# A change to a kernel

A Trainium2 kernel in Tile for eight cores. Each change is traced through the code before it is run; then its result is given, and at the end why.

## The inputs

From the reference program:

~~~python
kernel_name = 'mk_xattn_seq_d1_seqx_r4_6f484b'
~~~

The reference program's inputs, by name, type and shape, before any split over the cores:

~~~text
x: bfloat16 [16, 256, 256]
ctx_1024: bfloat16 [16, 256, 256]
L0_xattn_sa_wq: bfloat16 [256, 256]
L0_xattn_sa_bq: bfloat16 [256]
L0_xattn_sa_wk: bfloat16 [256, 256]
L0_xattn_sa_bk: bfloat16 [256]
L0_xattn_sa_wv: bfloat16 [256, 256]
L0_xattn_sa_bv: bfloat16 [256]
L0_xattn_sa_wo: bfloat16 [256, 256]
L0_xattn_sa_bo: bfloat16 [256]
L0_xattn_ca_wq: bfloat16 [256, 256]
L0_xattn_ca_bq: bfloat16 [256]
L0_xattn_ca_wk: bfloat16 [256, 256]
L0_xattn_ca_bk: bfloat16 [256]
L0_xattn_ca_wv: bfloat16 [256, 256]
L0_xattn_ca_bv: bfloat16 [256]
L0_xattn_ca_wo: bfloat16 [256, 256]
L0_xattn_ca_bo: bfloat16 [256]
L0_xattn_ln1_g: bfloat16 [256]
L0_xattn_ln1_b: bfloat16 [256]
L0_xattn_ln2_g: bfloat16 [256]
L0_xattn_ln2_b: bfloat16 [256]
L0_xattn_ln3_g: bfloat16 [256]
L0_xattn_ln3_b: bfloat16 [256]
L0_xattn_router_w: bfloat16 [256, 8]
L0_xattn_router_b: bfloat16 [8]
L0_xattn_e_w1: bfloat16 [8, 256, 1024]
L0_xattn_e_b1: bfloat16 [8, 1024]
L0_xattn_e_w2: bfloat16 [8, 1024, 256]
L0_xattn_e_b2: bfloat16 [8, 256]
~~~

## The kernel

This version passes the check below. Parts that the changes do not touch are left out, as marked.

~~~python
from concourse import bass, mybir
import concourse.tile as tile
from concourse.libnrt import PhysicalAddress, get_dma_mask_from_physical, logical_to_physical_core_id
from concourse.masks import make_identity
F32 = mybir.dt.float32
BF = mybir.dt.bfloat16
F16 = mybir.dt.float16
I32 = mybir.dt.int32
U32 = mybir.dt.uint32
ACT = mybir.ActivationFunctionType
ALU = mybir.AluOpType
AX = mybir.AxisListType
ET = mybir.EngineType
H, HD, D, FF, E = 16, 16, 256, 1024, 8
SHIFT = 20.0
def input_shard_spec():
    c = ("core_a", "core_b", "hbm")
    return {"x": (c, None, None), "ctx_1024": (c, None, None)}
def kernel(tc, ins, outs):
    nc = tc.nc
    P = 128
    NT = 4
    T = NT * P
    NS = 2 * T
    out = outs[0]
    I = lambda n: ins["L0_xattn_" + n]
    import contextlib
    with contextlib.ExitStack() as st:
        cp = st.enter_context(tc.sbuf_pool(name="const", bufs=1))
        wk = st.enter_context(tc.sbuf_pool(name="work", bufs=2))
        aps = contextlib.ExitStack()
        pa = aps.enter_context(tc.psum_pool(name="psa", bufs=2))
        ident = cp.tile([P, P], BF, name="ident")
        make_identity(nc, ident[:])
        ones = cp.tile([P, P], BF, name="ones")
        nc.vector.memset(ones[:], 1.0)
        msk = cp.tile([P, 8], F32, name="msk")
# ... lines 38 to 42 left out
        mhalf = cp.tile([P, 2], F32, name="mhalf")
        nc.vector.memset(mhalf[:], -0.5)
        shiftc = cp.tile([P, 1], F32, name="shiftc")
        nc.vector.memset(shiftc[:], -SHIFT)
        e0 = cp.tile([P, P], BF, name="e0")
        nc.vector.memset(e0[:], 0.0)
        nc.vector.memset(e0[0:1, :], 1.0)
        def load_w(name, eng):
            t = cp.tile([P, 2, D], BF, name="w_" + name)
            eng.dma_start(out=t[:], in_=I(name).rearrange("(a p) f -> p a f", p=P))
            return t
        x_sb = cp.tile([P, NT, D], BF, name="in_x")
        c_sb = cp.tile([P, NT, D], BF, name="in_c")
        xv = ins["x"].rearrange("b (i p) d -> p b i d", p=P)
        cv = ins["ctx_1024"].rearrange("b (i p) d -> p b i d", p=P)
        W = {}
        bc = {}
        def load_bc(n, eng, width=D):
            t = cp.tile([P, width], BF, name="bc_" + n)
            eng.dma_start(out=t[:], in_=I(n)[:].partition_broadcast(P))
            bc[n] = t
        cols0 = cp.tile([4, P], BF, name="cols0")
        colsA = cp.tile([12, P], BF, name="colsA")
        colsB = cp.tile([64, P], BF, name="colsB")
        def load_col(t, j, n, eng):
            eng.dma_start(out=t[2 * j:2 * j + 2, :], in_=I(n).rearrange("(a p) -> a p", p=P))
# ... lines 69 to 91 left out
        rw = cp.tile([P, 2, E], BF, name="rw")
        nc.sync.dma_start(out=rw[:], in_=I("router_w").rearrange("(a p) e -> p a e", p=P))
        b2 = cp.tile([E, D], BF, name="b2")
        nc.sync.dma_start(out=b2[:], in_=I("e_b2")[:, :])
        w1 = [cp.tile([P, 2, FF], BF, name=f"w1_{e}") for e in range(E)]
        w2 = [cp.tile([P, 8, D], BF, name=f"w2_{e}") for e in range(E)]
        st.enter_context(tc.manual_schedule(engines={ET.PE, ET.Activation, ET.DVE, ET.Pool}))
        ident16 = cp.tile([P, P], F16, name="ident16")
        nc.gpsimd.tensor_copy(ident16[:], ident[:])
        tri = cp.tile([P, P], BF, name="tri")
        nc.gpsimd.affine_select(out=tri[:], in_=ones[:], compare_op=ALU.is_gt, fill=0.0,
                                base=0, pattern=[[1, P]], channel_multiplier=-1)
        iota_s = cp.tile([P, T], F16, name="iota_s")
        nc.gpsimd.iota(iota_s[:], pattern=[[1, T]], base=1, channel_multiplier=0,
                       allow_small_or_imprecise_dtypes=True)
        iota_e = cp.tile([P, E], F32, name="iota_e")
        nc.gpsimd.iota(iota_e[:], pattern=[[1, E]], base=0, channel_multiplier=0,
                       allow_small_or_imprecise_dtypes=True)
        sid = cp.tile([P, NS // P], F32, name="sid")
        nc.gpsimd.iota(sid[:], pattern=[[P, NS // P]], base=1, channel_multiplier=1,
                       allow_small_or_imprecise_dtypes=True)
        colS = cp.tile([P, 4], F32, name="colS")
        colA = cp.tile([P, 12], F32, name="colA")
        colB = cp.tile([P, 64], F32, name="colB")
        CB = {"sa_bq": 0, "sa_bk": 2, "ca_bq": 4, "ca_bk": 6, "ln1_g": 8, "ln1_b": 10, "ln2_g": 12, "ln2_b": 14}
        def col(n, g):
            k = CB[n] + g
            return colS[:, k:k + 1] if k < 4 else colA[:, k - 4:k - 3]
        def cols_T(src, n, dst):
            ps = pa.tile([P, n], BF, name="pcol", tag="M")
            nc.tensor.transpose(ps[:], src[:], ident[:n, :n])
            nc.vector.tensor_copy(dst[:], ps[:])
        def pair_T(src, dst, b, act=False):
            ps = pa.tile([P, 2, 2, P], BF, name="tp", tag="M")
            for i in range(2):
                for a in range(2):
                    nc.tensor.transpose(ps[:, a, i, :], src[:, 2 * b + i, a * P:(a + 1) * P], ident[:])
            o = dst[:, :, b * 256:(b + 1) * 256]
            i = ps[:].rearrange("p a i t -> p a (i t)")
            if act:
                nc.scalar.copy(o, i)
            else:
                nc.vector.tensor_copy(o, i)
        def proj_T(wt, srcT, g, tsl, dst, bias, act=False):
            n = tsl.stop - tsl.start
            ps = pa.tile([P, 512], F32, name="pj", tag="M")
            for a in range(2):
                nc.tensor.matmul(ps[:, :n], lhsT=wt[:, a, g * P:(g + 1) * P], rhs=srcT[:, a, tsl],
                                 start=(a == 0), stop=(a == 1))
            if act:
                nc.scalar.activation(dst, ps[:, :n], ACT.Identity, bias=bias)
            else:
                nc.vector.tensor_scalar(out=dst, in0=ps[:, :n], scalar1=bias, scalar2=None, op0=ALU.add)
        def proj_V(wt, srcT, V, bv, b):
            ps = pa.tile([P, 2, D], F32, name="pv", tag="M")
            for i in range(2):
                for a in range(2):
                    nc.tensor.matmul(ps[:, i, :], lhsT=srcT[:, a, (2 * b + i) * P:(2 * b + i + 1) * P],
                                     rhs=wt[:, a, :], start=(a == 0), stop=(a == 1))
            nc.vector.tensor_tensor(out=V[:, 2 * b:2 * b + 2, :, 0:HD],
                                    in0=ps[:].rearrange("p i (h e) -> p i h e", h=H),
                                    in1=bv[:].rearrange("p (h e) -> p h e", h=H).unsqueeze(1).to_broadcast(
                                        [P, 2, H, HD]), op=ALU.add)
        att = contextlib.ExitStack()
        ap_ = att.enter_context(tc.sbuf_pool(name="attn", bufs=1))
        xT = ap_.tile([P, 2, T], BF, name="xT")
        cT = ap_.tile([P, 2, T], BF, name="cT")
        Qs = ap_.tile([P, 2, T], BF, name="Qs")
        Qc = ap_.tile([P, 2, T], BF, name="Qc")
        Kb = [ap_.tile([P, 2, T], BF, name=f"Kb{k}") for k in range(2)]
        Ks = ap_.tile([P, H, T], BF, name="Ks")
        Kc32 = ap_.tile([P, H, T // 2], F32, name="Kc")
        Kc = Kc32[:].bitcast(BF)
        Vs = ap_.tile([P, NT, H, HD + 1], BF, name="Vs")
        Vc = ap_.tile([P, NT, H, HD + 1], BF, name="Vc")
        x1T = ap_.tile([P, 2, T], BF, name="x1T")
        x2 = cp.tile([P, NT, D], BF, name="x2")
        x2T = cp.tile([P, 2, T], BF, name="x2T")
        nc.gpsimd.memset(Vs[:, :, :, HD:HD + 1], 1.0)
        nc.gpsimd.memset(Vc[:, :, :, HD:HD + 1], 1.0)
        nc.gpsimd.memset(Kc32[:], 0.0)
        yst32 = [cp.tile([P, 2, T // 2], F32, name=f"yst{k}") for k in range(3)]
        yst = [t[:].bitcast(BF) for t in yst32]
        def mask_K(K, kb, u):
            for h in (2 * u, 2 * u + 1):
                nc.vector.tensor_scalar(out=K[:, h, :], in0=kb[:, h // 8, :], scalar1=msk[:, h % 8:h % 8 + 1],
                                        scalar2=None, op0=ALU.mult)
        def spread_K():
            v = Kc.rearrange("p (g j) t -> p j g t", j=8)
            for j in range(8):
                r = slice(HD * j, HD * j + HD)
                nc.sync.dma_start(out=v[r, j], in_=Kb[1][r, :, :])
            load_experts()
        def load_experts():
            for e in range(E):
                nc.sync.dma_start(out=w1[e][:], in_=I("e_w1")[e].rearrange("(a p) f -> p a f", p=P))
                nc.sync.dma_start(out=w2[e][:], in_=I("e_w2")[e].rearrange("(a p) d -> p a d", p=P))
        class Post:
            def __init__(self, b, O, wo, bo, res, g, bb, dstT, tail=False, split=False):
                self.__dict__.update(b=b, O=O, wo=wo, bo=bo, res=res, g=g, bb=bb, dstT=dstT, tail=tail, split=split, ps={})
            def norm(self):
                rec = wk.tile([P, 2, H], F32, name="rec")
                nc.vector.reciprocal(rec[:], self.O[:, :, :, HD])
                self.on = wk.tile([P, 2, D], BF, name="on")
                nc.vector.tensor_tensor(out=self.on[:].rearrange("p q (h e) -> p q h e", h=H),
                                        in0=self.O[:, :, :, 0:HD],
                                        in1=rec[:].unsqueeze(3).to_broadcast([P, 2, H, HD]), op=ALU.mult)
            def tr(self):
                self.oT = wk.tile([P, 2, 2, P], BF, name="oT")
                if self.tail:
                    for q in range(2):
                        ps = pa.tile([P, 2, P], BF, name="tp", tag="S")
                        for a in range(2):
                            nc.tensor.transpose(ps[:, a, :], self.on[:, q, a * P:(a + 1) * P], ident[:])
                        (nc.vector.tensor_copy if q else nc.scalar.copy)(self.oT[:, q], ps[:])
                    return
                ps = pa.tile([P, 2, 2, P], BF, name="tp", tag="M")
                for q in range(2):
                    for a in range(2):
                        nc.tensor.transpose(ps[:, q, a, :], self.on[:, q, a * P:(a + 1) * P], ident[:])
                nc.vector.tensor_copy(self.oT[:], ps[:])
            def pre(self, q):
                if q == 0 or self.tail:
                    self.psb = pa.tile([P, 2, D], F32, name="pw", tag="M")
                self.ps[q] = self.psb[:, q, :]
                nc.tensor.matmul(self.ps[q], lhsT=e0[:], rhs=bc[self.bo][:], start=True, stop=False)
                self.res(self.ps[q], 2 * self.b + q)
            def wo_(self):
                for q in range(2):
                    if not self.tail:
                        self.pre(q)
                    for a in range(2):
                        nc.tensor.matmul(self.ps[q], lhsT=self.oT[:, q, a, :], rhs=self.wo[:, a, :],
                                         start=False, stop=(a == 1))
                self.mv = wk.tile([P, 2, 2], F32, name="mv")
                stats = wk.tile([P, 2, 6], F32, name="stats")
                self.rstd = wk.tile([P, 2], F32, name="rstd")
                for q in range(2):
                    nc.vector.bn_stats(stats[:, q, :], self.ps[q])
                for q in range(2):
                    nc.vector.bn_aggr(self.mv[:, q, :], stats[:, q, :])
                nc.vector.tensor_scalar(out=self.rstd[:], in0=self.mv[:, :, 1], scalar1=1e-5, scalar2=None,
                                        op0=ALU.add)
                nc.gpsimd.tensor_tensor(out=self.rstd[:], in0=self.rstd[:], in1=mhalf[:], op=ALU.pow)
            def z_(self):
                self.z = wk.tile([P, 2, D], BF, name="z")
                for q in range(2):
                    nc.vector.tensor_scalar(out=self.z[:, q, :], in0=self.ps[q], scalar1=self.mv[:, q, 0:1],
                                            scalar2=self.rstd[:, q:q + 1], op0=ALU.subtract, op1=ALU.mult)
            def trz(self):
                pss = [pa.tile([P, 2, P], BF, name="tz", tag="S" if self.tail else "M") for a in range(2)]
                for q in range(2):
                    for a in range(2):
                        nc.tensor.transpose(pss[a][:, q, :], self.z[:, q, a * P:(a + 1) * P], ident[:])
                for a in range(2):
                    o = self.dstT[:, a, self.b * 256:(self.b + 1) * 256]
                    i = pss[a][:].rearrange("p q t -> p (q t)")
                    if self.split and a == 0:
                        nc.scalar.activation(o, i, ACT.Identity, bias=col(self.bb, a), scale=col(self.g, a))
                    else:
                        nc.vector.tensor_scalar(out=o, in0=i, scalar1=col(self.g, a), scalar2=col(self.bb, a),
                                                op0=ALU.mult, op1=ALU.add)
        def res_sa(ps, i):
            nc.tensor.matmul(ps, lhsT=ident[:], rhs=x_sb[:, i, :], start=False, stop=False)
        def res_ca(ps, i):
            for a in range(2):
                nc.tensor.matmul(ps[:, a * P:(a + 1) * P], lhsT=x1T[:, a, i * P:(i + 1) * P], rhs=ident[:],
                                 start=False, stop=False)
        def q_ca(b, g):
            sl = slice(b * 256, b * 256 + 256)
            proj_T(W["ca_wq"], x1T, g, sl, Qc[:, g, sl], col("ca_bq", g), act=(b == 0 and g == 0))
        def warm(n):
            ps = pa.tile([P, 512], F32, name="warm", tag="S")
            for _ in range(n):
                nc.tensor.matmul(ps[:], lhsT=ident[:], rhs=w1[0][:, 0, 0:512], start=True, stop=True)
        lg = cp.tile([P, NT, E], F32, name="lg")
        mx = cp.tile([P, NT, 8], F32, name="mx")
        ix = cp.tile([P, NT, 8], U32, name="ix")
        def logits(b):
            plg = pa.tile([P, 2, E], F32, name="plg", tag="M")
            for q in range(2):
                i = 2 * b + q
                for a in range(2):
                    nc.tensor.matmul(plg[:, q, :], lhsT=x2T[:, a, i * P:(i + 1) * P], rhs=rw[:, a, :],
                                     start=(a == 0), stop=(a == 1))
            nc.vector.tensor_tensor(out=lg[:, 2 * b:2 * b + 2], in0=plg[:],
                                    in1=bc["router_b"][:].unsqueeze(1).to_broadcast([P, 2, E]), op=ALU.add)
            for q in range(2):
                nc.vector.max(mx[:, 2 * b + q, :], lg[:, 2 * b + q, :])
            for q in range(2):
                nc.vector.max_index(ix[:, 2 * b + q, :], mx[:, 2 * b + q, :], lg[:, 2 * b + q, :])
        def x2_rows(b, act=False):
            ps = pa.tile([P, 2, 2, P], BF, name="tx", tag="M")
            for q in range(2):
                i = 2 * b + q
                for a in range(2):
                    nc.tensor.transpose(ps[:, q, a, :], x2T[:, a, i * P:(i + 1) * P], ident[:])
            o = x2[:, 2 * b:2 * b + 2, :]
            i = ps[:].rearrange("p q a d -> p q (a d)")
            if act:
                nc.scalar.copy(o, i)
            else:
                nc.vector.tensor_copy(o, i)
        units = []
        for Q, K, V, causal in ((Qs, Ks, Vs, True), (Qc, Kc, Vc, False)):
            for b in range(2):
                for u in range(8):
                    units.append((Q, K, V, causal, b, u))
        NU = len(units)
        pt = {}
        Ot = {}
        def scores(n):
            Q, K, V, causal, b, u = units[n]
            S = pa.tile([P, 2, 512], F32, name="S", tag="S")
            w = 384 if causal else 512
            for j in range(2):
                h = 2 * u + j
                for kt in range(2):
                    q0 = kt * P if causal else 0
                    nq = 256 - q0
                    nc.tensor.matmul(S[:, j, kt * 256:kt * 256 + nq],
                                     lhsT=K[:, h, b * 256 + kt * P: b * 256 + kt * P + P],
                                     rhs=Q[:, h // 8, b * 256 + q0: b * 256 + 256],
                                     start=True, stop=True, skip_group_check=True)
            p = ap_.tile([P, 2, w], BF, name="p", tag="p", bufs=4)
            pt[n] = p
            nc.scalar.activation(p[:], S[:, :, 0:w], ACT.Exp, bias=shiftc[:], scale=0.25)
            if causal:
                pm = p[:].rearrange("p j (c s) -> p j c s", s=P)[:, :, 0:3:2, :]
                nc.gpsimd.affine_select(out=pm, in_=pm, compare_op=ALU.is_ge, fill=0.0, base=0,
                                        pattern=[[0, 2], [0, 2], [1, P]], channel_multiplier=-1)
        def av(n):
            Q, K, V, causal, b, u = units[n]
            if n % 8 == 0:
                Ot[n // 8] = pa.tile([P, 2, 512], F32, name="o", tag="O", bufs=1)
            O = o_view(n // 8)
            p = pt.pop(n)
            for j in range(2):
                h = 2 * u + j
                for qt in range(2):
                    kts = [0] if (causal and qt == 0) else [0, 1]
                    for kt in kts:
                        o0 = kt * 256 + (qt * P if not (causal and kt == 1) else 0)
                        nc.tensor.matmul(O[:, qt, h, :], lhsT=p[:, j, o0:o0 + P], rhs=V[:, 2 * b + kt, h, :],
                                         start=(kt == kts[0]), stop=(kt == kts[-1]))
        def o_view(k):
            return Ot[k][:, :, 0:H * (HD + 1)].rearrange("p q (h e) -> p q h e", h=H)
        full = slice(0, T)
        pair_T(x_sb, xT, 0)
        pair_T(x_sb, xT, 1, act=True)
        cols_T(cols0, 4, colS)
        proj_T(W["sa_wq"], xT, 0, full, Qs[:, 0, :], col("sa_bq", 0))
        proj_T(W["sa_wk"], xT, 0, full, Kb[0][:, 0, :], col("sa_bk", 0), act=True)
        mask_K(Ks, Kb[0], 0)
        proj_T(W["sa_wq"], xT, 1, full, Qs[:, 1, :], col("sa_bq", 1), act=True)
        scores(0)
        mask_K(Ks, Kb[0], 1)
        proj_T(W["sa_wk"], xT, 1, full, Kb[0][:, 1, :], col("sa_bk", 1), act=True)
        scores(1)
        mask_K(Ks, Kb[0], 2)
        mask_K(Ks, Kb[0], 3)
        proj_V(W["sa_wv"], xT, Vs, bc["sa_bv"], 0)
        posts = {}
        def start_post(k):
            b = k % 2
            if k < 2:
                posts[k] = Post(b, o_view(k), W["sa_wo"], "sa_bo", res_sa, "ln1_g", "ln1_b", x1T, split=(k == 0))
            else:
                posts[k] = Post(b, o_view(k), W["ca_wo"], "ca_bo", res_ca, "ln2_g", "ln2_b", x2T, tail=(k == 3), split=(k == 3))
            if k == 3:
                posts[k].pre(0)
                posts[k].pre(1)
            posts[k].norm()
        todo = {n: [] for n in range(NU + 1)}
        def at(n, f, *args, **kw):
            todo[n].append(lambda: f(*args, **kw))
        for u in range(4, 8):
            at(u - 4, mask_K, Ks, Kb[0], u)
        at(0, cols_T, colsA, 12, colA)
        at(1, pair_T, c_sb, cT, 0)
        at(2, pair_T, c_sb, cT, 1)
        at(3, proj_T, W["ca_wk"], cT, 0, full, Kb[1][:, 0, :], col("ca_bk", 0))
        at(4, proj_T, W["ca_wk"], cT, 1, full, Kb[1][:, 1, :], col("ca_bk", 1))
        at(4, spread_K)
        at(5, proj_V, W["sa_wv"], xT, Vs, bc["sa_bv"], 1)
        at(6, proj_V, W["ca_wv"], cT, Vc, bc["ca_bv"], 0)
        at(12, proj_V, W["ca_wv"], cT, Vc, bc["ca_bv"], 1)
        for k in range(3):
            at(16 + k, nc.gpsimd.memset, yst32[k][:], 0.0)
        at(20, cols_T, colsB, 64, colB)
        for k in range(3):
            n0 = 8 * k + 8
            at(n0 + 1, lambda k=k: posts[k].tr())
            at(n0 + 2, lambda k=k: posts[k].wo_())
            at(n0 + 4, lambda k=k: posts[k].z_())
            at(n0 + 5, lambda k=k: posts[k].trz())
            if k < 2:
                todo[n0 + 5] += [(lambda k=k, g=g: q_ca(k, g)) for g in range(2)]
        at(30, x2_rows, 0)
        at(31, logits, 0)
        for n in range(NU):
            if n + 2 < NU:
                scores(n + 2)
            if n >= 1:
                av(n - 1)
                if n % 8 == 0:
                    start_post(n // 8 - 1)
            for f in todo[n]:
                f()
        av(NU - 1)
        start_post(3)
        posts[3].tr()
        posts[3].wo_()
        warm(4)
        posts[3].z_()
        posts[3].trz()
        logits(1)
        x2_rows(1, act=True)
        warm(2)
        att.close()
        rt = st.enter_context(tc.sbuf_pool(name="route", bufs=1, reuse_waits="tile"))
        ixf = rt.tile([P, 2, NT], F32, name="ixf")
        nc.vector.tensor_copy(ixf[:], ix[:, :, 0:2].rearrange("p i k -> p k i"))
        M12 = rt.tile([P, 2, NT, E], BF, name="M12")
        C12 = rt.tile([P, 2, NT, E], BF, name="C12")
        ie_b = iota_e[:].unsqueeze(1).unsqueeze(1).to_broadcast([P, 2, NT, E])
        ix_b = ixf[:].unsqueeze(3).to_broadcast([P, 2, NT, E])
        nc.vector.tensor_tensor(out=M12[:], in0=ie_b, in1=ix_b, op=ALU.is_equal)
        M = rt.tile([P, NT, E], BF, name="M")
        C = rt.tile([P, NT, E], BF, name="C")
        nc.vector.tensor_tensor(out=M[:], in0=M12[:, 0], in1=M12[:, 1], op=ALU.add)
        ex = rt.tile([P, NT, 8], F32, name="ex")
        nc.gpsimd.tensor_tensor(out=ex[:], in0=mx[:], in1=mx[:, :, 0:1].to_broadcast([P, NT, 8]), op=ALU.subtract)
        nc.scalar.activation(ex[:], ex[:], ACT.Exp)
        ptot = pa.tile([P, 2, E], F32, name="ptot", tag="M")
        for i in range(NT):
            nc.tensor.matmul(ptot[:, 0, :], lhsT=ones[:], rhs=M[:, i], start=(i == 0), stop=(i == NT - 1))
        ppos = pa.tile([P, NT, E], F32, name="ppos", tag="M")
        for i in range(NT):
            for j in range(i + 1):
                nc.tensor.matmul(ppos[:, i, :], lhsT=(tri if j == i else ones)[:], rhs=M[:, j, :],
                                 start=(j == 0), stop=(j == i))
        nc.vector.tensor_tensor(out=C12[:], in0=ie_b, in1=ix_b, op=ALU.is_gt)
        toti = rt.tile([1, 2, E], I32, name="toti")
        nc.vector.tensor_scalar(out=toti[:, 0, :], in0=ptot[0:1, 0, :], scalar1=1.0, scalar2=float(T),
                                op0=ALU.max, op1=ALU.min)
        nc.vector.tensor_tensor(out=C[:], in0=C12[:, 0], in1=C12[:, 1], op=ALU.add)
        sme = rt.tile([P, NT], F32, name="sme")
        dp = rt.tile([P, NT], F32, name="dp")
        nc.vector.tensor_reduce(out=sme[:], in_=ex[:], axis=AX.X, op=ALU.add)
        nc.vector.tensor_tensor(out=dp[:], in0=ex[:, :, 1], in1=ex[:, :, 0], op=ALU.subtract)
        p1 = rt.tile([P, NT, E], F32, name="p1")
        nc.vector.scalar_tensor_tensor(out=p1[:], in0=ppos[:], scalar=1.0, in1=M[:],
                                       op0=ALU.add, op1=ALU.mult)
        nc.vector.reciprocal(sme[:], sme[:])
        nc.vector.tensor_tensor(out=dp[:], in0=dp[:], in1=sme[:], op=ALU.mult)
        nc.scalar.activation(dp[:], dp[:], ACT.Exp)
        poff = pa.tile([P, E], F32, name="poff", tag="M")
        for i in range(NT):
            nc.tensor.matmul(poff[:], lhsT=ones[:], rhs=C[:, i], start=(i == 0), stop=(i == NT - 1))
        warm(3)
        tot = rt.tile([P, E], F32, name="tot")
        offi = toti[:, 1, :]
        why = "counts and offsets are clamped on the vector engine before the load"
        def regs(eng, row):
            _, vals = nc.values_load_multi_w_load_instructions(
                toti[0:1, row, :], engines=[eng], min_val=0 if row else 1, max_val=NS if row else T,
                skip_runtime_bounds_check_because=why)
            return vals
# ... lines 461 to 464 left out
        def shape_regs(e):
            r = nc.tensor.shape_register(e)
            nc.tensor.move_shape([r], [[(1, cnt_pe[e])]])
            a = nc.scalar.shape_register(e)
            nc.scalar.move_shape([a], [[(1, cnt_act[e])]])
            v = nc.vector.shape_register(e)
            nc.vector.move_shape([v], [[(1, cnt_dve[e])]])
            shp[e] = (r, a, v)
        NST = NS // P
        yT = rt.tile([P, 2, NS + T], BF, name="yT")
        sel, pd, xg, hT, py = {}, {}, {}, {}, {}
        def open_pp():
            aps.close()
            return st.enter_context(tc.psum_pool(name="psm", bufs=2, reuse_waits="tile"))
        def make_sel(e):
            v = shp[e][2]
            sel[e] = wk.tile([P, NT, T], BF, name="sel", tag="sel", bufs=2)
            for i in range(NT):
                nc.vector.tensor_scalar(out=sel[e][:, i, :].shape_from_register(v),
                                        in0=iota_s[:].shape_from_register(v),
                                        scalar1=p1[:, i, e:e + 1], scalar2=None, op0=ALU.is_equal)
        def disp_mm(e, a, i):
            r = shp[e][0]
            if i == 0:
                pd[e, a] = pp.tile([P, 512], F32, name=f"pd{a}", tag=f"D{a}", bufs=1)
            nc.tensor.matmul(pd[e, a][:].shape_from_register(r), lhsT=x2[:, i, a * P:(a + 1) * P],
                             rhs=sel[e][:, i, :].shape_from_register(r), start=(i == 0), stop=(i == NT - 1))
        def disp_cp(e, a):
            v = shp[e][2]
            xg[e, a] = wk.tile([P, T], BF, name=f"xg{a}", tag=f"xg{a}", bufs=2)
            nc.vector.tensor_copy(xg[e, a][:].shape_from_register(v), pd[e, a][:].shape_from_register(v))
        def l1(e, ft):
            r, a_, _ = shp[e]
            if ft == 0:
                hT[e] = wk.tile([P, 8, T], BF, name="hT", tag="hT", bufs=2)
            ps = pp.tile([P, 512], F32, name="ph", tag="M", bufs=4)
            for a in range(2):
                nc.tensor.matmul(ps[:, :].shape_from_register(r), lhsT=w1[e][:, a, ft * P:(ft + 1) * P],
                                 rhs=xg[e, a][:].shape_from_register(r), start=(a == 0), stop=(a == 1))
            nc.scalar.activation(hT[e][:, ft, :].shape_from_register(a_), ps[:, :].shape_from_register(a_),
                                 ACT.Gelu, bias=colB[:, e * 8 + ft:e * 8 + ft + 1])
        def l2(e, ft):
            r = shp[e][0]
            if ft == 0:
                py[e] = pp.tile([P, 2, 512], F32, name="py", tag="S", bufs=1)
            for a in range(2):
                nc.tensor.matmul(py[e][:, a, :].shape_from_register(r), lhsT=w2[e][:, ft, a * P:(a + 1) * P],
                                 rhs=hT[e][:, ft, :].shape_from_register(r), start=(ft == 0), stop=(ft == 7))
        def y_out(e):
            a_ = shp[e][1]
            for a in range(2):
                nc.scalar.activation(yst[e % 3][:, a, :].shape_from_register(a_),
                                     py[e][:, a, :].shape_from_register(a_), ACT.Copy)
        def y_place(e):
            nc.vector.tensor_copy(yT[:, :, bass.ds(off_last if e == E - 1 else off_dve[e], T)], yst[e % 3])
        Comb = rt.tile([P, NST, T], BF, name="Comb")
        def comb_parts(s, eng):
            c0 = wk.tile([P, 2, T], BF, name="c0", tag="c0" if eng is nc.vector else "c1")
            yield eng.tensor_scalar(out=c0[:], in0=srow[:], scalar1=sid[:, s:s + 1], scalar2=None, op0=ALU.is_equal)
            yield eng.tensor_tensor(out=c0[:], in0=c0[:], in1=wrow[:], op=ALU.mult)
            yield eng.tensor_tensor(out=Comb[:, s, :], in0=c0[:, 0], in1=c0[:, 1], op=ALU.add)
        def row(src, idn, dst, k):
            ps = pp.tile([P, 512], F32, name="prow", tag="M", bufs=4)
            for i in range(NT):
                nc.tensor.matmul(ps[:, i * P:(i + 1) * P], lhsT=src[:, k, i:i + 1].to_broadcast([P, P]),
                                 rhs=idn[:], start=True, stop=True)
            nc.vector.tensor_copy(dst[:, k, :], ps[:])
# ... lines 532 to 550 left out
        wts = rt.tile([P, 2, NT], F32, name="wts")
        wd2 = rt.tile([P, 2, NT, E], F32, name="wd2")
        wd = rt.tile([P, NT, E], BF, name="wd")
        sm = rt.tile([P, 2, NT, E], F32, name="sm")
        slot = rt.tile([P, 2, NT], F32, name="slot")
        wts16 = rt.tile([P, 2, NT], BF, name="wts16")
        slot16 = rt.tile([P, 2, NT], F16, name="slot16")
        srow = rt.tile([P, 2, T], F16, name="srow")
        wrow = rt.tile([P, 2, T], BF, name="wrow")
        wdT = rt.tile([E, NT, P], BF, name="wdT")
        p2 = rt.tile([P, NT, E], F32, name="p2")
        def prep():
            nc.vector.tensor_scalar(out=wts[:, 0], in0=dp[:], scalar1=1.0, scalar2=None, op0=ALU.add)
            nc.vector.reciprocal(wts[:, 0], wts[:, 0])
            nc.vector.tensor_tensor(out=wts[:, 1], in0=dp[:], in1=wts[:, 0], op=ALU.mult)
            nc.vector.tensor_copy(wts16[:], wts[:])
            nc.gpsimd.tensor_tensor(out=p2[:], in0=p1[:], in1=tot[:].unsqueeze(1).to_broadcast([P, NT, E]),
                                    op=ALU.add)
            nc.gpsimd.tensor_tensor(out=sm[:], in0=M12[:], in1=p2[:].unsqueeze(1).to_broadcast([P, 2, NT, E]),
                                    op=ALU.mult)
            nc.gpsimd.tensor_tensor(out=wd2[:], in0=M12[:], in1=wts[:].unsqueeze(3).to_broadcast([P, 2, NT, E]),
                                    op=ALU.mult)
            nc.gpsimd.tensor_tensor(out=wd[:], in0=wd2[:, 0], in1=wd2[:, 1], op=ALU.add)
        def prep2():
            nc.vector.tensor_reduce(out=slot[:], in_=sm[:], axis=AX.X, op=ALU.add)
            nc.vector.tensor_copy(slot16[:], slot[:])
        def prep_wd():
            pwt = pp.tile([E, NT, P], BF, name="pwt", tag="M", bufs=4)
            for i in range(NT):
                nc.tensor.transpose(pwt[:, i, :], wd[:, i, :], ident[:])
            nc.vector.tensor_copy(wdT[:], pwt[:])
        ysb = rt.tile([P, NST, D], BF, name="ysb")
        pc = {}
        def y_rows(s):
            ps = pp.tile([P, 2, P], BF, name="pyt", tag=f"D{s % 2}", bufs=1)
            for a in range(2):
                nc.tensor.transpose(ps[:, a, :], yT[:, a, s * P:(s + 1) * P], ident[:])
            psv = ps[:].rearrange("p a d -> p (a d)")
            if s % 2:
                nc.vector.tensor_copy(ysb[:, s, :], psv)
            else:
                nc.scalar.copy(ysb[:, s, :], psv)
        def combine_head(i):
            pc[i] = pp.tile([P, 512], F32, name="pc", tag="M", bufs=4)[:, :D]
            nc.tensor.matmul(pc[i], lhsT=ident[:], rhs=x2[:, i, :], start=True, stop=False)
            nc.tensor.matmul(pc[i], lhsT=wdT[:, i, :], rhs=b2[:], start=False, stop=False)
        def combine(i, tiles):
            for s in tiles:
                nc.tensor.matmul(pc[i], lhsT=Comb[:, s, i * P:(i + 1) * P], rhs=ysb[:, s, :],
                                 start=False, stop=(s == NST - 1))
# ... lines 601 to 652 left out
        mine = [rt.tile([P, D], BF, name=f"mine{i}") for i in range(NT)]
        every = [rt.tile([P, 8, D], BF, name=f"every{i}") for i in range(NT)]
# ... lines 655 to 658 left out
                def phys(r):
                    return logical_to_physical_core_id(arm.logical - rank + r, arm.node_id_4, trn_type="TRN2")
# ... lines 661 to 671 left out
        with tc.collective(replica_groups=[list(range(8))], shared_outs=[t[:] for t in every], sems=NT) as cc:
            mv3, rs3, tmp3 = {}, {}, {}
            for i in range(NT + 1):
                k = i - 1
                if i < NT:
                    ps = pc[i]
                    combine(i, range(half, NST))
                    st3 = wk.tile([P, 6], F32, name="st3")
                    nc.vector.bn_stats(st3[:], ps)
                    mv3[i] = wk.tile([P, 2], F32, name="mv3")
                    rs3[i] = wk.tile([P, 1], F32, name="rs3")
                    tmp3[i] = wk.tile([P, D], F32, name="tmp3")
# ... lines 684 to 696 left out
~~~

## The check

Each version is built for the chip and then run in the instruction-level simulator with its race detector on. The run must end, and the outputs must be finite and agree with the reference within bounds. A version can fail by a data race, a semaphore race, a deadlock, NaN or inf, wrong values, a read of memory that it has not written, or a refusal by the build. The simulator fills memory that was never written with NaN and refuses most reads of bytes that still belong to an earlier tile. Tile gives a tile its slot at its first write; tiles of one tag take their slots in the order in which the code first writes them, while other ready work may be reordered; a deadlock over slots is found when the kernel is built. The race detector takes semaphore waits and drains, with what follows from them, as order. Queue order serves between TensorE's matmuls and transposes, except in the row-tile case below; on another engine it does not order a compute instruction's write after an earlier compute instruction's read, whatever the distance. It also counts as data races, when nothing orders them, two engines on one PSUM bank and 32-partition quadrant, reads included; two matmuls from different row tiles of one tiling mode into one bank and quadrant; and two Pool instructions in which different Q7 cores both read or both write the same 16 partitions, the cores being counted from each operand's start partition. A wait on an engine's compute instruction covers its earlier compute instructions. Most reads of SBUF or PSUM bytes last written under another tensor's name are refused, padding included.

## Change 1, to the kernel above

~~~diff
--- before.py
+++ after.py
@@ -172,10 +172,9 @@
         nc.gpsimd.memset(Kc32[:], 0.0)
         yst32 = [cp.tile([P, 2, T // 2], F32, name=f"yst{k}") for k in range(3)]
         yst = [t[:].bitcast(BF) for t in yst32]
-        def mask_K(K, kb, u):
-            for h in (2 * u, 2 * u + 1):
-                nc.vector.tensor_scalar(out=K[:, h, :], in0=kb[:, h // 8, :], scalar1=msk[:, h % 8:h % 8 + 1],
-                                        scalar2=None, op0=ALU.mult)
+        def mask_K(K, kb, h):
+            nc.vector.tensor_scalar(out=K[:, h, :], in0=kb[:, h // 8, :], scalar1=msk[:, h % 8:h % 8 + 1],
+                                    scalar2=None, op0=ALU.mult)
         def spread_K():
             v = Kc.rearrange("p (g j) t -> p j g t", j=8)
             for j in range(8):
@@ -187,69 +186,57 @@
                 nc.sync.dma_start(out=w1[e][:], in_=I("e_w1")[e].rearrange("(a p) f -> p a f", p=P))
                 nc.sync.dma_start(out=w2[e][:], in_=I("e_w2")[e].rearrange("(a p) d -> p a d", p=P))
         class Post:
-            def __init__(self, b, O, wo, bo, res, g, bb, dstT, tail=False, split=False):
-                self.__dict__.update(b=b, O=O, wo=wo, bo=bo, res=res, g=g, bb=bb, dstT=dstT, tail=tail, split=split, ps={})
-            def norm(self):
-                rec = wk.tile([P, 2, H], F32, name="rec")
-                nc.vector.reciprocal(rec[:], self.O[:, :, :, HD])
-                self.on = wk.tile([P, 2, D], BF, name="on")
-                nc.vector.tensor_tensor(out=self.on[:].rearrange("p q (h e) -> p q h e", h=H),
-                                        in0=self.O[:, :, :, 0:HD],
-                                        in1=rec[:].unsqueeze(3).to_broadcast([P, 2, H, HD]), op=ALU.mult)
+            def __init__(self, i, O, wo, bo, res, g, bb, dstT, tail):
+                self.__dict__.update(i=i, O=O, wo=wo, bo=bo, res=res, g=g, bb=bb, dstT=dstT, tail=tail)
+                if tail:
+                    self.pre()
+                rec = wk.tile([P, H], F32, name="rec")
+                nc.vector.reciprocal(rec[:], O[:, :, HD])
+                self.on = wk.tile([P, D], BF, name="on")
+                nc.vector.tensor_tensor(out=self.on[:].rearrange("p (h e) -> p h e", h=H), in0=O[:, :, 0:HD],
+                                        in1=rec[:].unsqueeze(2).to_broadcast([P, H, HD]), op=ALU.mult)
             def tr(self):
-                self.oT = wk.tile([P, 2, 2, P], BF, name="oT")
+                self.oT = wk.tile([P, 2, P], BF, name="oT")
+                ps = pa.tile([P, 2, P], BF, name="tp", tag="S" if self.tail else "M")
+                for a in range(2):
+                    nc.tensor.transpose(ps[:, a, :], self.on[:, a * P:(a + 1) * P], ident[:])
+                nc.vector.tensor_copy(self.oT[:], ps[:])
+            def pre(self):
+                self.ps = pa.tile([P, D], F32, name="pw", tag="M")[:]
+                nc.tensor.matmul(self.ps, lhsT=e0[:], rhs=bc[self.bo][:], start=True, stop=False)
+                self.res(self.ps, self.i)
+            def wo_(self):
+                if not self.tail:
+                    self.pre()
+                for a in range(2):
+                    nc.tensor.matmul(self.ps, lhsT=self.oT[:, a, :], rhs=self.wo[:, a, :],
+                                     start=False, stop=(a == 1))
+                self.mv = wk.tile([P, 2], F32, name="mv")
+                stats = wk.tile([P, 6], F32, name="stats")
+                self.rstd = wk.tile([P, 1], F32, name="rstd")
+                nc.vector.bn_stats(stats[:], self.ps)
+                nc.vector.bn_aggr(self.mv[:], stats[:])
+                nc.vector.tensor_scalar(out=self.rstd[:], in0=self.mv[:, 1:2], scalar1=1e-5, scalar2=None,
+                                        op0=ALU.add)
+                nc.gpsimd.tensor_tensor(out=self.rstd[:], in0=self.rstd[:], in1=mhalf[:, 0:1], op=ALU.pow)
+            def z_(self):
+                self.z = wk.tile([P, D], BF, name="z")
+                nc.vector.tensor_scalar(out=self.z[:], in0=self.ps, scalar1=self.mv[:, 0:1],
+                                        scalar2=self.rstd[:], op0=ALU.subtract, op1=ALU.mult)
+            def trz(self):
                 if self.tail:
-                    for q in range(2):
-                        ps = pa.tile([P, 2, P], BF, name="tp", tag="S")
-                        for a in range(2):
-                            nc.tensor.transpose(ps[:, a, :], self.on[:, q, a * P:(a + 1) * P], ident[:])
-                        (nc.vector.tensor_copy if q else nc.scalar.copy)(self.oT[:, q], ps[:])
-                    return
-                ps = pa.tile([P, 2, 2, P], BF, name="tp", tag="M")
-                for q in range(2):
-                    for a in range(2):
-                        nc.tensor.transpose(ps[:, q, a, :], self.on[:, q, a * P:(a + 1) * P], ident[:])
-                nc.vector.tensor_copy(self.oT[:], ps[:])
-            def pre(self, q):
-                if q == 0 or self.tail:
-                    self.psb = pa.tile([P, 2, D], F32, name="pw", tag="M")
-                self.ps[q] = self.psb[:, q, :]
-                nc.tensor.matmul(self.ps[q], lhsT=e0[:], rhs=bc[self.bo][:], start=True, stop=False)
-                self.res(self.ps[q], 2 * self.b + q)
-            def wo_(self):
-                for q in range(2):
-                    if not self.tail:
-                        self.pre(q)
-                    for a in range(2):
-                        nc.tensor.matmul(self.ps[q], lhsT=self.oT[:, q, a, :], rhs=self.wo[:, a, :],
-                                         start=False, stop=(a == 1))
-                self.mv = wk.tile([P, 2, 2], F32, name="mv")
-                stats = wk.tile([P, 2, 6], F32, name="stats")
-                self.rstd = wk.tile([P, 2], F32, name="rstd")
-                for q in range(2):
-                    nc.vector.bn_stats(stats[:, q, :], self.ps[q])
-                for q in range(2):
-                    nc.vector.bn_aggr(self.mv[:, q, :], stats[:, q, :])
-                nc.vector.tensor_scalar(out=self.rstd[:], in0=self.mv[:, :, 1], scalar1=1e-5, scalar2=None,
-                                        op0=ALU.add)
-                nc.gpsimd.tensor_tensor(out=self.rstd[:], in0=self.rstd[:], in1=mhalf[:], op=ALU.pow)
-            def z_(self):
-                self.z = wk.tile([P, 2, D], BF, name="z")
-                for q in range(2):
-                    nc.vector.tensor_scalar(out=self.z[:, q, :], in0=self.ps[q], scalar1=self.mv[:, q, 0:1],
-                                            scalar2=self.rstd[:, q:q + 1], op0=ALU.subtract, op1=ALU.mult)
-            def trz(self):
-                pss = [pa.tile([P, 2, P], BF, name="tz", tag="S" if self.tail else "M") for a in range(2)]
-                for q in range(2):
-                    for a in range(2):
-                        nc.tensor.transpose(pss[a][:, q, :], self.z[:, q, a * P:(a + 1) * P], ident[:])
+                    pss = [pa.tile([P, P], BF, name="tz", tag="S")[:] for a in range(2)]
+                else:
+                    t = pa.tile([P, 2, P], BF, name="tz", tag="M")
+                    pss = [t[:, a, :] for a in range(2)]
                 for a in range(2):
-                    o = self.dstT[:, a, self.b * 256:(self.b + 1) * 256]
-                    i = pss[a][:].rearrange("p q t -> p (q t)")
-                    if self.split and a == 0:
-                        nc.scalar.activation(o, i, ACT.Identity, bias=col(self.bb, a), scale=col(self.g, a))
+                    nc.tensor.transpose(pss[a], self.z[:, a * P:(a + 1) * P], ident[:])
+                for a in range(2):
+                    o = self.dstT[:, a, self.i * P:(self.i + 1) * P]
+                    if self.tail and a == 0:
+                        nc.scalar.activation(o, pss[a], ACT.Identity, bias=col(self.bb, a), scale=col(self.g, a))
                     else:
-                        nc.vector.tensor_scalar(out=o, in0=i, scalar1=col(self.g, a), scalar2=col(self.bb, a),
+                        nc.vector.tensor_scalar(out=o, in0=pss[a], scalar1=col(self.g, a), scalar2=col(self.bb, a),
                                                 op0=ALU.mult, op1=ALU.add)
         def res_sa(ps, i):
             nc.tensor.matmul(ps, lhsT=ident[:], rhs=x_sb[:, i, :], start=False, stop=False)
@@ -257,9 +244,15 @@
             for a in range(2):
                 nc.tensor.matmul(ps[:, a * P:(a + 1) * P], lhsT=x1T[:, a, i * P:(i + 1) * P], rhs=ident[:],
                                  start=False, stop=False)
-        def q_ca(b, g):
-            sl = slice(b * 256, b * 256 + 256)
-            proj_T(W["ca_wq"], x1T, g, sl, Qc[:, g, sl], col("ca_bq", g), act=(b == 0 and g == 0))
+        def q_ca(i):
+            ps = pa.tile([P, 2, P], F32, name="pq", tag="M")
+            for g in range(2):
+                for a in range(2):
+                    nc.tensor.matmul(ps[:, g, :], lhsT=W["ca_wq"][:, a, g * P:(g + 1) * P],
+                                     rhs=x1T[:, a, i * P:(i + 1) * P], start=(a == 0), stop=(a == 1))
+            for g in range(2):
+                nc.vector.tensor_scalar(out=Qc[:, g, i * P:(i + 1) * P], in0=ps[:, g, :],
+                                        scalar1=col("ca_bq", g), scalar2=None, op0=ALU.add)
         def warm(n):
             ps = pa.tile([P, 512], F32, name="warm", tag="S")
             for _ in range(n):
@@ -267,146 +260,131 @@
         lg = cp.tile([P, NT, E], F32, name="lg")
         mx = cp.tile([P, NT, 8], F32, name="mx")
         ix = cp.tile([P, NT, 8], U32, name="ix")
-        def logits(b):
-            plg = pa.tile([P, 2, E], F32, name="plg", tag="M")
-            for q in range(2):
-                i = 2 * b + q
-                for a in range(2):
-                    nc.tensor.matmul(plg[:, q, :], lhsT=x2T[:, a, i * P:(i + 1) * P], rhs=rw[:, a, :],
-                                     start=(a == 0), stop=(a == 1))
-            nc.vector.tensor_tensor(out=lg[:, 2 * b:2 * b + 2], in0=plg[:],
-                                    in1=bc["router_b"][:].unsqueeze(1).to_broadcast([P, 2, E]), op=ALU.add)
-            for q in range(2):
-                nc.vector.max(mx[:, 2 * b + q, :], lg[:, 2 * b + q, :])
-            for q in range(2):
-                nc.vector.max_index(ix[:, 2 * b + q, :], mx[:, 2 * b + q, :], lg[:, 2 * b + q, :])
-        def x2_rows(b, act=False):
-            ps = pa.tile([P, 2, 2, P], BF, name="tx", tag="M")
-            for q in range(2):
-                i = 2 * b + q
-                for a in range(2):
-                    nc.tensor.transpose(ps[:, q, a, :], x2T[:, a, i * P:(i + 1) * P], ident[:])
-            o = x2[:, 2 * b:2 * b + 2, :]
-            i = ps[:].rearrange("p q a d -> p q (a d)")
+        def logits(i):
+            plg = pa.tile([P, E], F32, name="plg", tag="M")
+            for a in range(2):
+                nc.tensor.matmul(plg[:], lhsT=x2T[:, a, i * P:(i + 1) * P], rhs=rw[:, a, :],
+                                 start=(a == 0), stop=(a == 1))
+            nc.vector.tensor_tensor(out=lg[:, i], in0=plg[:], in1=bc["router_b"][:], op=ALU.add)
+            nc.vector.max(mx[:, i, :], lg[:, i, :])
+            nc.vector.max_index(ix[:, i, :], mx[:, i, :], lg[:, i, :])
+        def x2_rows(i, act=False):
+            ps = pa.tile([P, 2, P], BF, name="tx", tag="M")
+            for a in range(2):
+                nc.tensor.transpose(ps[:, a, :], x2T[:, a, i * P:(i + 1) * P], ident[:])
+            src = ps[:].rearrange("p a d -> p (a d)")
             if act:
-                nc.scalar.copy(o, i)
+                nc.scalar.copy(x2[:, i, :], src)
             else:
-                nc.vector.tensor_copy(o, i)
+                nc.vector.tensor_copy(x2[:, i, :], src)
+        ORDER = (1, 3, 0, 2)
         units = []
         for Q, K, V, causal in ((Qs, Ks, Vs, True), (Qc, Kc, Vc, False)):
-            for b in range(2):
-                for u in range(8):
-                    units.append((Q, K, V, causal, b, u))
+            for i in ORDER:
+                kts = (0,) if causal and i % 2 == 0 else (0, 1)
+                nh = 8 // len(kts)
+                for u in range(H // nh):
+                    units.append((Q, K, V, causal, i, kts, range(u * nh, u * nh + nh)))
         NU = len(units)
-        pt = {}
-        Ot = {}
+        pt, Ot = {}, {}
         def scores(n):
-            Q, K, V, causal, b, u = units[n]
-            S = pa.tile([P, 2, 512], F32, name="S", tag="S")
-            w = 384 if causal else 512
-            for j in range(2):
-                h = 2 * u + j
-                for kt in range(2):
-                    q0 = kt * P if causal else 0
-                    nq = 256 - q0
-                    nc.tensor.matmul(S[:, j, kt * 256:kt * 256 + nq],
-                                     lhsT=K[:, h, b * 256 + kt * P: b * 256 + kt * P + P],
-                                     rhs=Q[:, h // 8, b * 256 + q0: b * 256 + 256],
+            Q, K, V, causal, i, kts, heads = units[n]
+            S = pa.tile([P, 1024], F32, name="S", tag="S")
+            c = 0
+            for h in heads:
+                for kt in kts:
+                    k0 = (i // 2) * 256 + kt * P
+                    nc.tensor.matmul(S[:, c:c + P], lhsT=K[:, h, k0:k0 + P],
+                                     rhs=Q[:, h // 8, i * P:(i + 1) * P],
                                      start=True, stop=True, skip_group_check=True)
-            p = ap_.tile([P, 2, w], BF, name="p", tag="p", bufs=4)
+                    c += P
+            p = ap_.tile([P, len(heads), len(kts), P], BF, name="p", tag="p", bufs=4)
             pt[n] = p
-            nc.scalar.activation(p[:], S[:, :, 0:w], ACT.Exp, bias=shiftc[:], scale=0.25)
+            nc.scalar.activation(p[:].rearrange("p h k q -> p (h k q)"), S[:], ACT.Exp, bias=shiftc[:], scale=0.25)
             if causal:
-                pm = p[:].rearrange("p j (c s) -> p j c s", s=P)[:, :, 0:3:2, :]
+                pm = p[:, :, len(kts) - 1, :]
                 nc.gpsimd.affine_select(out=pm, in_=pm, compare_op=ALU.is_ge, fill=0.0, base=0,
-                                        pattern=[[0, 2], [0, 2], [1, P]], channel_multiplier=-1)
+                                        pattern=[[0, len(heads)], [1, P]], channel_multiplier=-1)
         def av(n):
-            Q, K, V, causal, b, u = units[n]
-            if n % 8 == 0:
-                Ot[n // 8] = pa.tile([P, 2, 512], F32, name="o", tag="O", bufs=1)
-            O = o_view(n // 8)
+            Q, K, V, causal, i, kts, heads = units[n]
+            if heads[0] == 0:
+                Ot[causal, i] = pa.tile([P, H * (HD + 1)], F32, name="o", tag="O")
+            O = Ot[causal, i][:].rearrange("p (h e) -> p h e", h=H)
             p = pt.pop(n)
-            for j in range(2):
-                h = 2 * u + j
-                for qt in range(2):
-                    kts = [0] if (causal and qt == 0) else [0, 1]
-                    for kt in kts:
-                        o0 = kt * 256 + (qt * P if not (causal and kt == 1) else 0)
-                        nc.tensor.matmul(O[:, qt, h, :], lhsT=p[:, j, o0:o0 + P], rhs=V[:, 2 * b + kt, h, :],
-                                         start=(kt == kts[0]), stop=(kt == kts[-1]))
-        def o_view(k):
-            return Ot[k][:, :, 0:H * (HD + 1)].rearrange("p q (h e) -> p q h e", h=H)
+            for j, h in enumerate(heads):
+                for kt in kts:
+                    nc.tensor.matmul(O[:, h, :], lhsT=p[:, j, kt, :], rhs=V[:, 2 * (i // 2) + kt, h, :],
+                                     start=(kt == 0), stop=(kt == kts[-1]))
+            return O if heads[-1] == H - 1 else None
+        def make_post(causal, i, O, tail=False):
+            if causal:
+                return Post(i, O, W["sa_wo"], "sa_bo", res_sa, "ln1_g", "ln1_b", x1T, tail)
+            return Post(i, O, W["ca_wo"], "ca_bo", res_ca, "ln2_g", "ln2_b", x2T, tail)
+        def mask_heads(lo, hi):
+            for h in range(lo, hi):
+                mask_K(Ks, Kb[0], h)
         full = slice(0, T)
         pair_T(x_sb, xT, 0)
         pair_T(x_sb, xT, 1, act=True)
         cols_T(cols0, 4, colS)
         proj_T(W["sa_wq"], xT, 0, full, Qs[:, 0, :], col("sa_bq", 0))
         proj_T(W["sa_wk"], xT, 0, full, Kb[0][:, 0, :], col("sa_bk", 0), act=True)
-        mask_K(Ks, Kb[0], 0)
+        mask_heads(0, 4)
         proj_T(W["sa_wq"], xT, 1, full, Qs[:, 1, :], col("sa_bq", 1), act=True)
         scores(0)
-        mask_K(Ks, Kb[0], 1)
+        mask_heads(4, 8)
         proj_T(W["sa_wk"], xT, 1, full, Kb[0][:, 1, :], col("sa_bk", 1), act=True)
         scores(1)
-        mask_K(Ks, Kb[0], 2)
-        mask_K(Ks, Kb[0], 3)
+        mask_heads(8, 12)
         proj_V(W["sa_wv"], xT, Vs, bc["sa_bv"], 0)
-        posts = {}
-        def start_post(k):
-            b = k % 2
-            if k < 2:
-                posts[k] = Post(b, o_view(k), W["sa_wo"], "sa_bo", res_sa, "ln1_g", "ln1_b", x1T, split=(k == 0))
-            else:
-                posts[k] = Post(b, o_view(k), W["ca_wo"], "ca_bo", res_ca, "ln2_g", "ln2_b", x2T, tail=(k == 3), split=(k == 3))
-            if k == 3:
-                posts[k].pre(0)
-                posts[k].pre(1)
-            posts[k].norm()
-        todo = {n: [] for n in range(NU + 1)}
+        todo = {n: [] for n in range(NU + 8)}
         def at(n, f, *args, **kw):
             todo[n].append(lambda: f(*args, **kw))
-        for u in range(4, 8):
-            at(u - 4, mask_K, Ks, Kb[0], u)
+        at(0, mask_heads, 12, 16)
         at(0, cols_T, colsA, 12, colA)
-        at(1, pair_T, c_sb, cT, 0)
+        at(1, proj_V, W["sa_wv"], xT, Vs, bc["sa_bv"], 1)
+        at(2, pair_T, c_sb, cT, 0)
         at(2, pair_T, c_sb, cT, 1)
         at(3, proj_T, W["ca_wk"], cT, 0, full, Kb[1][:, 0, :], col("ca_bk", 0))
-        at(4, proj_T, W["ca_wk"], cT, 1, full, Kb[1][:, 1, :], col("ca_bk", 1))
-        at(4, spread_K)
-        at(5, proj_V, W["sa_wv"], xT, Vs, bc["sa_bv"], 1)
-        at(6, proj_V, W["ca_wv"], cT, Vc, bc["ca_bv"], 0)
-        at(12, proj_V, W["ca_wv"], cT, Vc, bc["ca_bv"], 1)
+        at(3, proj_T, W["ca_wk"], cT, 1, full, Kb[1][:, 1, :], col("ca_bk", 1))
+        at(3, spread_K)
+        at(9, proj_V, W["ca_wv"], cT, Vc, bc["ca_bv"], 0)
+        at(11, proj_V, W["ca_wv"], cT, Vc, bc["ca_bv"], 1)
         for k in range(3):
-            at(16 + k, nc.gpsimd.memset, yst32[k][:], 0.0)
+            at(13 + k, nc.gpsimd.memset, yst32[k][:], 0.0)
         at(20, cols_T, colsB, 64, colB)
-        for k in range(3):
-            n0 = 8 * k + 8
-            at(n0 + 1, lambda k=k: posts[k].tr())
-            at(n0 + 2, lambda k=k: posts[k].wo_())
-            at(n0 + 4, lambda k=k: posts[k].z_())
-            at(n0 + 5, lambda k=k: posts[k].trz())
-            if k < 2:
-                todo[n0 + 5] += [(lambda k=k, g=g: q_ca(k, g)) for g in range(2)]
-        at(30, x2_rows, 0)
-        at(31, logits, 0)
+        def schedule_post(n, causal, i, O):
+            post = make_post(causal, i, O)
+            at(n + 1, post.tr)
+            at(n + 2, post.wo_)
+            at(n + 4, post.z_)
+            at(n + 5, post.trz)
+            if causal:
+                at(n + 6, q_ca, i)
+            else:
+                at(n + 6, logits, i)
+                at(n + 6, x2_rows, i)
         for n in range(NU):
             if n + 2 < NU:
                 scores(n + 2)
             if n >= 1:
-                av(n - 1)
-                if n % 8 == 0:
-                    start_post(n // 8 - 1)
+                O = av(n - 1)
+                if O is not None:
+                    schedule_post(n, units[n - 1][3], units[n - 1][4], O)
             for f in todo[n]:
                 f()
-        av(NU - 1)
-        start_post(3)
-        posts[3].tr()
-        posts[3].wo_()
-        warm(4)
-        posts[3].z_()
-        posts[3].trz()
-        logits(1)
-        x2_rows(1, act=True)
+        O = av(NU - 1)
+        last = make_post(False, ORDER[-1], O, tail=True)
+        for n in range(NU, NU + 8):
+            for f in todo[n]:
+                f()
+        last.tr()
+        last.wo_()
+        warm(3)
+        last.z_()
+        last.trz()
+        logits(ORDER[-1])
+        x2_rows(ORDER[-1], act=True)
         warm(2)
         att.close()
         rt = st.enter_context(tc.sbuf_pool(name="route", bufs=1, reuse_waits="tile"))
~~~

### Trace

1. The hunks in order.
- `mask_K` takes one head `h` instead of a pair; it touches `Ks`, `Kb[0]`, `msk`.
- `Post` works on one 128-row tile `i`. It touches work tags rec, on, oT, mv, stats, rstd, z and PSUM tags M and S. `pre` runs in the constructor when `tail` is set.
- `q_ca(i)` makes both halves of `Qc` for one tile from one M tile `pq`.
- `logits(i)` and `x2_rows(i)` handle one tile each.
- `units` is rebuilt over `ORDER = (1, 3, 0, 2)`, with 4 or 8 heads per unit. `scores` fills `S` [P, 1024]. `av` uses an O tile of [P, 272] in tag O, now with the pool's bufs=2.
- The prologue uses `mask_heads`. The `todo` times move and are filled by `schedule_post`.
- The main loop calls `schedule_post` when a tile's last head is done; the epilogue drains `todo[NU..NU+7]` and then runs the last post.

2. PSUM space. S is 1024 x 4 = 4096 bytes, 2 banks, times 2 slots = 4 banks. O is 272 x 4 = 1088 bytes, padded to 1 bank, times 2 = 2. M is at most one bank, times 2 = 2. The total is 8 of 8 banks. `p` is 8 x 128 x 2 = 2048 bytes in 4 slots, as the old cross-attention `p` was. It fits.

3. Unit numbering by hand. Causal i=1 has kts (0,1), so `nh` = 4 and it has 4 units: n=0..3. Causal i=3: n=4..7. Causal i=0 has kts (0,), `nh` = 8, 2 units: n=8,9. Causal i=2: n=10,11. Cross-attention always has two key tiles, 4 units each: i=1 is n=12..15, i=3 is 16..19, i=0 is 20..23, i=2 is 24..27. `NU` is 28.

4. Score columns. With 4 heads x 2 key tiles or 8 x 1, `c` runs 0,128,...,896, so eight 128-column matmuls fill `S` exactly, four to a bank, none crossing a bank. Each has `start=True, stop=True`, so nothing accumulates across neighbours. The Trainium skill says `first_mm` clears bits and not data, so earlier columns of the bank survive. The flat view of `p` has the same (h, k, q) order.

5. Causal mask. `pm = p[:, :, len(kts) - 1, :]` picks the diagonal key tile: index 1 for odd i, 0 for even i. The condition is q - k >= 0 over the heads and 128 queries. In `av`, `O[:, h, :]` groups open and close one head at a time, `start=(kt == 0)`, so no two groups are open together. The values hold.

6. Do the self-attention inputs exist in time? `scores(0)` reads heads 0..3, after `mask_heads(0, 4)`. `scores(1)` reads 4..7, after `mask_heads(4, 8)`. `scores(2)`, at n=0, reads 8..11, after `mask_heads(8, 12)`. `scores(3)`, at n=1, reads 12..15, masked in `todo[0]`. `Vs` tiles 2 and 3 come in `todo[1]` and are first read by `av(4)` at n=5. Closed.

7. Tag M slots. `pw` is held from `wo_` to `z_`. For causal i=3 (n=8) that is iterations 10 to 12; iteration 11 writes `pv` and then `tp`. Two tiles pass through the other slot in turn: each is read out before the next is written, and Tile takes slots from the free pool. At 12, `z_` of i=3 precedes `wo_` of i=0 in the list. At the end, `pw` of cross i=0 (iteration 26) and the tail's `pw` are both held, but `todo[28]` runs `z_` before `todo[29]` asks for an M tile. No cycle of waits is found if a freed slot may be taken.

8. Work tags. `on` is written at n and read at n+1; `mv` and `rstd` live from n+2 to n+4. The closest posts are two iterations apart (8, 10, 12), and `z_` is listed before the later post's `wo_`. Two slots suffice.

9. Is `Qc` written before cross-attention scores read it? Its only printed writer is `q_ca`. The post of causal i=1 is made when `av(3)` returns O, at n=4, so `at(n + 6, q_ca, i)` puts `q_ca(1)` in `todo[10]`. The loop body begins with `scores(n + 2)`, and `for f in todo[n]` comes last. At n=10 the first call is `scores(12)`, which is the first cross-attention unit of i=1. It reads `Q[:, h // 8, i * P:(i + 1) * P]`, here `Qc[:, 0, 128:256]`.

`q_ca(1)` follows it in the same iteration. Could an earlier call have filled these bytes? The first `q_ca` of all is this one, and `Qc` has no memset. In the old code `q_ca(0, .)` sat at 13 and `scores(16)` at n=14, so the writer came first.

10. The same place for the other tiles. i=3: post at 8, `q_ca(3)` in `todo[14]`, `scores(16)` at the top of n=14: again one call too early. i=0: post at 10, writer at 16, `scores(20)` at 18: in order. i=2: post at 12, writer at 18, `scores(24)` at 22: in order.

11. Could scheduling repair step 9? Tile derives its dependencies from the traced order; a read traced before the write becomes a write-after-read edge, holding `q_ca` back behind the read. PE is also under `manual_schedule`, so its order is the code's order. The read therefore meets bytes of `Qc` that no instruction has written, on every schedule.

12. Other new readers. `Kc` gets its memset and `spread_K` in `todo[3]`, before n=10. `Vc` is written in `todo[9]` and `todo[11]`; `av(12)` runs at n=13. `colA` is made in `todo[0]`; `trz` of the first post runs at 9. `x1T` for each i is written at n+5, before `q_ca` and `res_ca`. Those close.

13. Ranking. Step 9 is certain and comes first at unit 12, before any later output. Bad values would also flow through the exponential as NaN, but the read of unwritten `Qc` precedes that. The slot question of step 7 is only a possibility. The forecast is a read of memory never written.

Verdict before the run: it reads memory that it has not written, or goes out of bounds (chance of passing: 4 in 100).

### Result

The version read memory that it had not written, or went out of bounds.

~~~text
concourse.bass_interp.WorkerFailure: Worker process crashed during simulation: 1 (exit code 1), 2 (exit code 1), 3 (exit code 1), 4 (exit code 1), 5 (exit code 1), 6 (exit code 1), 7 (exit code 1), 8 (exit code 1)
Worker 1 raised RuntimeError: Attempt to read data for sbuf tensor Qc_210 (id: 61) accessed memory that's uninitialized
(The other workers' errors are in this exception's `raised`, and on stderr.)
~~~

## Trying a fix

Step 9 found it: `Qc_210` is `Qc`, which `scores(12)` reads at n=10 before `q_ca(1)` in `todo[10]`. Step 10 names the same slip for i=3 at n=14. The writer must directly follow `trz`, one iteration earlier.

~~~diff
--- before.py
+++ after.py
@@ -361,5 +361,5 @@
             at(n + 5, post.trz)
             if causal:
-                at(n + 6, q_ca, i)
+                at(n + 5, q_ca, i)
             else:
                 at(n + 6, logits, i)
~~~

The `q_ca` calls now follow their own `trz` in `todo[9]`, `todo[13]`, `todo[15]` and `todo[17]`; the readers come at n=10, 14, 18 and 22. No space is added. At 13, `tz`, `pq` and `tp` pass through the one M slot that `pw` of i=0 leaves free, each read out before the next, so no cycle shows. A later fault hidden by the first read is the remaining risk. Chance of passing: 88 in 100.

The patched version passed the check.

The run confirms that the read came before the write; the patched version was not run on a chip. The patch cures the fault and keeps the change, giving up the iteration between each `trz` and its `q_ca`. Tiles 0 and 2 move though they were in order. "must directly follow `trz`" is too strong: a writer after `trz` and before `scores(n + 2)` in the tied iteration would also do.

## Why change 1 failed

The rule is Tile's: it derives dependencies from traced order, so a read traced first makes the later write wait. Before the change each half's `q_ca` ran one iteration ahead of its first reader; for the second half that is `todo[21]` against `scores(24)` at n=22.

A chip would be harmed: `scores(12)` and `scores(16)` would use whatever bytes lay in `Qc` (not run).

The trace in hindsight. The cause is the right one. Steps 9 and 10 decided it, and both hold. Step 11 rests partly on how Tile orders a read traced before its write, and the message agrees with it.

Step 1 is loose about the epilogue: `make_post`, and with it the tail's `pre`, runs before `todo[NU..NU+7]` is drained, as step 7 takes it; only `tr` and what follows run after.

Since the failing version reached the simulator, the build found no slot deadlock, which settles step 7's open doubt for it. The patched version also passed, with one more tile, `pq`, going through tag M at iteration 13 while `pw` of tile 0 is held.

To carry over. When units or tile order change in a loop that runs `scores(n + 2)` ahead and its `todo` list last, compute for each tile the iteration of the write and of the first read, and count a tie as the read coming first.
